# A change to a kernel

A Trainium2 kernel in Tile. Each change is traced through the code before it is run; then its result is given, and at the end why.

## The inputs

The reference program's inputs, by name, type and shape:

~~~text
L0_attn_input_tensor: float32 [8, 512, 256]
L0_attn_ln_gamma: float32 [256]
L0_attn_ln_beta: float32 [256]
L0_attn_W_in: float32 [256, 1160]
L0_attn_b_in: float32 [1160]
L0_attn_A_log: float32 [8]
L0_attn_D_skip: float32 [8]
L0_attn_dt_bias: float32 [8]
L0_attn_W_out: float32 [512, 256]
L0_attn_b_out: float32 [256]
L0_ffn_Wq: float32 [256, 256]
L0_ffn_bq: float32 [256]
L0_ffn_Wk: float32 [256, 256]
L0_ffn_bk: float32 [256]
L0_ffn_Wv: float32 [256, 256]
L0_ffn_bv: float32 [256]
L0_ffn_Wo: float32 [256, 256]
L0_ffn_bo: float32 [256]
L0_ffn_router_w: float32 [256, 1]
L0_ffn_router_b: float32 [1]
L0_ffn_W1: float32 [4, 256, 1024]
L0_ffn_b1: float32 [4, 1024]
L0_ffn_W2: float32 [4, 1024, 256]
L0_ffn_b2: float32 [4, 256]
L0_ffn_ln1_g: float32 [256]
L0_ffn_ln1_b: float32 [256]
L0_ffn_ln2_g: float32 [256]
L0_ffn_ln2_b: float32 [256]
~~~

## The kernel

This version passes the check below. Parts that the changes do not touch are left out, as marked.

~~~python
from contextlib import ExitStack
import concourse.bass as bass
import concourse.tile as tile
from concourse import mybir
from concourse.masks import make_identity, make_upper_triangular, make_lower_triangular
from concourse._compat import with_exitstack
F32 = mybir.dt.float32
FR = mybir.dt.float32r
BF = mybir.dt.bfloat16
I32 = mybir.dt.int32
AF = mybir.ActivationFunctionType
ALU = mybir.AluOpType
AX = mybir.AxisListType
P = 128
DM = 256
KD = DM // P
BATCH = 8
SEQ = 512
NC = SEQ // P
INNER = 512
STATE = 64
MH = 8
MHD = INNER // MH
PROJ = 2 * INNER + 2 * STATE + MH
AH = 16
AD = DM // AH
SLOT = 32
NG = AH * SLOT // P
GH = P // SLOT
NE = 4
DFF = 1024
NF = DFF // P
EPS = 1e-5
R_GAM = 0
R_BET = 2
R_BQ = 4
R_BK = 6
R_BV = 8
R_BIN = 10
R_ALL = 19
@with_exitstack
def mamba_attention_experts(ctx: ExitStack, tc: tile.TileContext, x, ln_g, ln_b, W_in, b_in, A_log, D_skip, dt_bias, W_out,
                            b_out, Wq, bq, Wk, bk, Wv, bv, Wo, bo, router_w, router_b, W1, b1, W2, b2, ln1_g, ln1_b, ln2_g,
                            ln2_b, out):
    nc = tc.nc
    PSUM = bass.MemoryType.PSUM
    cp = ctx.enter_context(tc.tile_pool(name="const", bufs=1))
    small = ctx.enter_context(tc.tile_pool(name="small", bufs=3))
    def const(shape, name, dtype=F32, pool=cp):
        return pool.tile(shape, dtype, tag=name, name=name)
    xv = x.rearrange("b (c p) d -> b p c d", p=P)
    ov = out.rearrange("b (c p) d -> b p c d", p=P)
    orow = out.rearrange("b s d -> (b s) d")
    NT = BATCH * NC + NE - 1
    ystack = ExitStack()
    yp = ystack.enter_context(tc.tile_pool(name="ypool", bufs=1, side="right"))
    Y = [const([P, NC, DM + 1], f"y{b}", pool=yp) for b in range(BATCH)]
    KEY = const([P, BATCH * NC], "KEY")
    ROW = const([P, BATCH * NC], "ROW", I32)
    TE, TE1, TE2, TE3 = (const([1, NT], f"TE{i}", I32) for i in range(4))
    drs = ctx.enter_context(tc.tile_pool(name="d_sorted", bufs=1, space=bass.MemoryType.DRAM))
    SX = drs.tile([NT * P, DM + 1], F32, tag="SX", name="SX")
    def Yx(b):
        return Y[b][:, :, 0:DM]
    ident = const([P, P], "ident")
    make_identity(nc, ident)
    mhalf = const([P, NC], "mhalf")
    nc.gpsimd.memset(mhalf, -0.5)
    col = const([P, R_ALL], "col")
    def bcast(vec, n, name, pool=cp):
        t = const([P, n], name, pool=pool)
        nc.scalar.dma_start(out=t, in_=vec.partition_broadcast(P))
        return t
    g1_bc = bcast(ln1_g, DM, "g1_bc")
    b1_bc = bcast(ln1_b, DM, "b1_bc")
    g2_bc = bcast(ln2_g, DM, "g2_bc")
    rb_bc = bcast(router_b, 1, "rb_bc")
    rw_bc = bcast(router_w.rearrange("d o -> (d o)"), DM, "rw_bc")
    def over_tiles(t):
        return t[:, None, :].to_broadcast([P, NC, DM])
    def moments(src, tag):
        st = small.tile([P, NC, 6], F32, tag="bn_st", name=f"st_{tag}")
        mv = small.tile([P, NC, 2], F32, tag="bn_mv", name=f"mv_{tag}")
        for c in range(NC):
            nc.vector.bn_stats(st[:, c, :], src[:, c, :])
            nc.vector.bn_aggr(mv[:, c, :], st[:, c, :])
        ve = small.tile([P, NC], F32, tag="bn_ve", name=f"ve_{tag}")
        nc.vector.tensor_scalar(ve, mv[:, :, 1], EPS, None, ALU.add)
        rstd = small.tile([P, NC], F32, tag="bn_rs", name=f"rs_{tag}")
        nc.gpsimd.tensor_tensor(rstd, ve, mhalf, ALU.pow)
        return mv, rstd
    def normalize(dst, src, tag):
        mv, rstd = moments(src, tag)
        for c in range(NC):
            nc.vector.tensor_scalar(dst[:, c, :], src[:, c, :], mv[:, c, 0:1], rstd[:, c : c + 1], ALU.subtract, ALU.mult)
    MV = const([P, BATCH, NC, 2], "MV")
# ... lines 97 to 130 stand in the diff
                    r, h, l = raw[:, k, us], hi[:, k, us], lo[:, k, us]
                    if by_head:
                        r = r.rearrange("p (h e) -> p h e", e=AD)
                        h, l = (t.rearrange("p (e h) -> p h e", e=AD) for t in (h, l))
# ... lines 135 to 170 stand in the diff
            nc.vector.scalar_tensor_tensor(dtl[:, k, :], dtw[:, k, :], g, dth[:, k, :], ALU.mult, ALU.subtract)
        SQ = [[const([P, 8, SEQ], f"sq{i}{hf}", BF, pool=wp) for hf in range(2)] for i in range(2)]
        SK = [[const([P, 8, SEQ], f"sk{i}{hf}", BF, pool=wp) for hf in range(2)] for i in range(2)]
        for i in range(2):
            for hf in range(2):
# ... lines 176 to 182 stand in the diff
        for b in range(BATCH):
            nc.gpsimd.iota(Y[b][:, :, DM : DM + 1].bitcast(I32), pattern=[[P, NC], [1, 1]], base=b * SEQ, channel_multiplier=1)
        Vw = [const([P, NC, AH, SLOT], f"Vw{i}", pool=wp) for i in range(2)]
        for v in Vw:
            nc.gpsimd.memset(v, 1.0)
# ... lines 188 to 195 stand in the diff
                    nc.vector.bn_aggr(MV[:, b, c, :], bn[:, c, :])
                ve = small.tile([P, NC], F32, tag="bn_ve", name=f"ve_x{b}")
                nc.vector.tensor_scalar(ve, MV[:, b, :, 1], EPS, None, ALU.add)
                nc.gpsimd.tensor_tensor(RS[:, b, :], ve, mhalf, ALU.pow)
                v2 = small.tile([P, NC], F32, tag="bn_v2", name=f"v2_{b}")
                nc.vector.tensor_tensor(v2, RS[:, b, :], RS[:, b, :], ALU.mult)
                nc.vector.tensor_tensor(v2, v2, MV[:, b, :, 1], ALU.mult)
                nc.vector.tensor_scalar(v2, v2, EPS, None, ALU.add)
# ... lines 204 to 210 stand in the diff
                ps = bank(ps_m, f"ps_t{b}_{k}")
                for c in range(NC):
                    nc.tensor.transpose(ps[:, c * P : (c + 1) * P], Y[b][:, c, k * P : (k + 1) * P], ident)
                hi, lo = st["x"][k]
                nc.scalar.copy(hi, ps)
                nc.vector.tensor_tensor(lo, ps, hi, ALU.subtract)
                if k == KD - 1:
                    nc.gpsimd.tensor_tensor(Yx(b), Yx(b), over_tiles(bo_bc), ALU.add)
            def project(i, hf):
                wh, wl = (Wq2, Wk2)[i]
                ps = bank(ps_m, f"ps_p{b}_{i}_{hf}")
                n = 0
                for k in range(KD):
                    for w, x in ((wh, 0), (wl, 0), (wh, 1)):
# ... lines 225 to 232 stand in the diff
                nc.gpsimd.tensor_tensor(parts[:, 2, :], rest, parts[:, 1, :], ALU.subtract)
                nc.sync.dma_start(out=st["D"][i][:, hf * P : (hf + 1) * P, :].rearrange("x p n -> p x n"), in_=parts)
            def values(cc):
                ps = bank(ps_m, f"ps_v{b}_{cc}")
                for c in range(2):
                    cs = slice((2 * cc + c) * P, (2 * cc + c + 1) * P)
                    n = 0
                    for k in range(KD):
                        for x, w in ((0, 0), (0, 1), (1, 0)):
                            nc.tensor.matmul(ps[:, c * DM : (c + 1) * DM], st["x"][k][x][:, cs], Wv2[w][:, k, :], start=n == 0, stop=n == 3 * KD - 1)
                            n += 1
                nc.scalar.copy(Vw[b % 2][:, 2 * cc : 2 * cc + 2, :, 0:AD], ps.rearrange("p (c h e) -> p c h e", c=2, e=AD))
            def steps():
                ps = bank(ps_m, f"ps_dt{b}")
                for c in range(NC):
                    n = 0
                    for k in range(KD):
                        for x, w in ((0, dth), (0, dtl), (1, dth)):
                            nc.tensor.matmul(ps[:, c * MH : (c + 1) * MH], st["x"][k][x][:, c * P : (c + 1) * P], w[:, k, :],
                                             start=n == 0, stop=n == 3 * KD - 1)
                            n += 1
                d = DTL[:, b * NC : (b + 1) * NC, :]
                nc.vector.tensor_tensor(d, ps[:, 0 : NC * MH].rearrange("p (c h) -> p c h", h=MH),
                                        R2[:, b, :, None].to_broadcast([P, NC, MH]), ALU.mult)
                nc.vector.tensor_tensor(d, d, dtb[:, None, :].to_broadcast([P, NC, MH]), ALU.add)
            def spread(i, hf):
                S = (SQ, SK)[i][b % 2][hf]
                D = st["D"][i][:, hf * P : (hf + 1) * P, :].rearrange("x (e h) n -> x e (h n)", e=AD)
# ... lines 261 to 263 left out
                else:
                    for r, n, x in ((0, 3, 0), (3, 2, 1), (5, 1, 2)):
                        src = D[x : x + 1].to_broadcast([n, AD, 8 * SEQ]) if n > 1 else D[x]
                        nc.sync.dma_start(out=S[16 * r : 16 * (r + n), :, :].rearrange("p h n -> p (h n)"), in_=src)
            return {"norm": norm, "turn": turn, "project": project, "values": values, "steps": steps, "spread": spread}
        def maxima(b):
            mx = [two.tile([P, NC, 8], F32, tag=f"mx{hf}", name=f"mx{b}_{hf}") for hf in range(2)]
            def unit(n):
                h, c = n // 4, n % 4
                ps = bank(ps_a, f"sa{b}_{n}")
                nc.tensor.matmul(ps, SQ[b % 2][h // 8][0:96, h % 8, c * P : (c + 1) * P], SK[b % 2][h // 8][0:96, h % 8, :],
                                 start=True, stop=True)
                nc.vector.tensor_reduce(mx[h // 8][:, c, h % 8 : h % 8 + 1], ps, AX.X, ALU.max, negate=True)
            def finish(hf):
                mp = two.tile([P, NC, 3, 8], BF, tag="mp", name=f"mp{b}_{hf}")
                rest = two.tile([P, NC, 8], F32, tag="mr", name=f"mr{b}_{hf}")
                nc.vector.tensor_copy(mp[:, :, 0, :], mx[hf])
                nc.vector.tensor_tensor(rest, mx[hf], mp[:, :, 0, :], ALU.subtract)
                nc.vector.tensor_copy(mp[:, :, 1, :], rest)
                nc.vector.tensor_tensor(mp[:, :, 2, :], rest, mp[:, :, 1, :], ALU.subtract)
                ps = ps_m.tile([P, 2, 512], BF, tag="bank", name=f"ps_mx{b}_{hf}")
                for c in range(NC):
                    nc.tensor.transpose(ps[0:24, 0, c * P : (c + 1) * P], mp[:, c, :, :].rearrange("p x h -> p (x h)"), identb)
                mt = two.tile([24, SEQ], BF, tag="mt", name=f"mt{b}_{hf}")
                nc.scalar.copy(mt, ps[0:24, 0, :])
                nc.sync.dma_start(out=SQ[b % 2][hf][96:99, :, :], in_=mt)
            return unit, finish
        def outputs(b):
            st = {"N": dr.tile([GH, 2, AD, NG, SEQ], F32, tag="N", name=f"N{b}"), "R": dr.tile([AH, SEQ], F32, tag="R", name=f"R{b}")}
            def scores(g, c):
                ee = three.tile([P, GH, SEQ], F32, tag="ee", name=f"ee{b}_{g}_{c}")
                steps = []
                for j in range(GH):
                    def one_head(j=j):
                        h = 4 * g + j
                        ps = bank(ps_b, f"sb{b}_{g}_{c}_{j}")
                        nc.tensor.matmul(ps, SK[b % 2][h // 8][0:99, h % 8, c * P : (c + 1) * P], SQ[b % 2][h // 8][0:99, h % 8, :],
                                         start=True, stop=True)
                        nc.scalar.activation(ee[:, j, :], ps, AF.Exp)
                    steps.append(one_head)
                return ee, steps
            def av(g, c, ee):
                if c == 0:
                    st["acc"] = bank(ps_v, f"ps_av{b}_{g}")
                acc = st["acc"]
                for j in range(GH):
                    nc.tensor.matmul(acc[j * SLOT : (j + 1) * SLOT, :], Vw[b % 2][:, c, 4 * g + j, :], ee[:, j, :],
                                     start=c == 0, stop=c == NC - 1)
                if c == NC - 1:
                    U = two.tile([P, SEQ], F32, tag="U", name=f"U{b}_{g}")
                    nc.scalar.copy(U, acc)
                    nc.sync.dma_start(out=st["N"].rearrange("j s e g n -> (j s e) g n")[:, g, :], in_=U)
            def divide():
                N, R = st["N"], st["R"]
                st["a"] = one.tile([P, KD, SEQ], F32, tag="at", name=f"at{b}")
                for s in range(2):
                    nc.sync.dma_start(out=st["a"][64 * s : 64 * s + 64, :, :], in_=N[:, 0, :, 2 * s : 2 * s + 2, :])
                den = two.tile([P, 64], F32, tag="den", name=f"den{b}")
                nc.sync.dma_start(out=den, in_=N[:, 1, 0, :, :].rearrange("j g (x n) -> j g x n", x=8))
                nc.vector.reciprocal(den, den)
                nc.sync.dma_start(out=R.rearrange("h (x n) -> (h x) n", x=8), in_=den)
                rb = one.tile([P, KD, SEQ], F32, tag="rb", name=f"rb{b}")
                for s in range(2):
                    for j in range(GH):
                        nc.sync.dma_start(out=rb[64 * s + 16 * j : 64 * s + 16 * j + 16, :, :],
                                          in_=R[4 * j + 2 * s : 4 * j + 2 * s + 2, :].partition_broadcast(16))
                for k in range(KD):
                    nc.gpsimd.tensor_tensor(st["a"][:, k, :], st["a"][:, k, :], rb[:, k, :], ALU.mult)
            def out_proj(cc):
                ps = bank(ps_m, f"ps_wo{b}_{cc}")
                for c in range(2):
                    cs = slice((2 * cc + c) * P, (2 * cc + c + 1) * P)
                    for k in range(KD):
                        nc.tensor.matmul(ps[:, c * DM : (c + 1) * DM], st["a"][:, k, cs], Wo_sb[:, k, :], start=k == 0, stop=k == KD - 1)
                y = Yx(b)[:, 2 * cc : 2 * cc + 2, :]
                nc.vector.tensor_tensor(y, y, ps.rearrange("p (c d) -> p c d", c=2), ALU.add)
            def norm():
# ... lines 341 to 428 stand in the diff
        key = KEY
        nc.vector.tensor_scalar(key, key, rb_bc[:, 0:1], None, ALU.add)
        ki, kf, up = rt([P, N], "ki", I32), rt([P, N], "kf"), rt([P, N], "up")
        nc.vector.tensor_copy(ki, key)
        nc.vector.tensor_copy(kf, ki)
        nc.vector.tensor_tensor(up, kf, key, ALU.is_gt)
        nc.vector.tensor_tensor(kf, kf, up, ALU.subtract)
        nc.vector.tensor_copy(ki, kf)
        nc.vector.tensor_scalar(ki, ki, NE - 1, None, ALU.bitwise_and)
        nc.vector.tensor_copy(kf, ki)
        oh = rt([P, NE, N], "oh")
        for e in range(NE):
            nc.vector.tensor_scalar(oh[:, e, :], kf, float(e), None, ALU.is_equal)
        below = rt([P, P], "below")
        make_upper_triangular(nc, below, val=1.0, diag=False)
        ones = rt([P, P], "ones")
        nc.gpsimd.memset(ones, 1.0)
        ps = ps_r.tile([P, 2 * P], F32, tag="rank", name="ps_rank")
# ... lines 447 to 453 left out
        for i in range(5):
            d, nxt = 1 << i, sums[i % 2]
            nc.vector.tensor_copy(nxt[:, :, 0:d], cur[:, :, 0:d])
            nc.vector.tensor_tensor(nxt[:, :, d:N], cur[:, :, d:N], cur[:, :, 0 : N - d], ALU.add)
            cur = nxt
        ti, tf, base = rt([P, NE], "ti", I32), rt([P, NE], "tf"), rt([P, NE + 1], "base")
        nc.vector.tensor_scalar(tf, cur[:, :, N - 1], float(P - 1), None, ALU.add)
# ... lines 461 to 464 left out
        for e in range(NE):
            nc.vector.tensor_tensor(base[:, e + 1 : e + 2], base[:, e : e + 1], tf[:, e : e + 1], ALU.add)
        row = rt([P, NE, N], "row")
        nc.vector.tensor_tensor(row, cur, count, ALU.subtract)
        nc.vector.tensor_tensor(row, row, ps[:, 0:P].rearrange("p (e t) -> p e t", e=NE), ALU.add)
        nc.vector.scalar_tensor_tensor(row, base[:, 0:NE, None].to_broadcast([P, NE, N]), float(P), row, ALU.mult, ALU.add)
        nc.vector.tensor_tensor(row, row, oh, ALU.mult)
        rowf = rt([P, N], "rowf")
        nc.vector.tensor_tensor(row[:, 0:2, :], row[:, 0:2, :], row[:, 2:4, :], ALU.add)
        nc.vector.tensor_tensor(rowf, row[:, 0, :], row[:, 1, :], ALU.add)
        nc.vector.tensor_copy(ROW, rowf)
        it, te, ge = rt([1, NT], "it"), rt([1, NT], "te"), rt([1, NT], "ge")
        nc.gpsimd.iota(TE, pattern=[[1, NT]], base=0, channel_multiplier=0)
        nc.vector.tensor_copy(it, TE)
        nc.vector.tensor_scalar(te, it, base[0:1, 1:2], None, ALU.is_ge)
        for e in (2, 3):
            nc.vector.tensor_scalar(ge, it, base[0:1, e : e + 1], None, ALU.is_ge)
            nc.vector.tensor_tensor(te, te, ge, ALU.add)
        nc.vector.tensor_copy(TE, te)
        nc.vector.tensor_scalar(TE2, te, float(DM), None, ALU.mult)
        nc.vector.tensor_scalar(TE1, te, float(DFF), None, ALU.mult)
        nc.vector.tensor_scalar(TE3, te, float(DFF * KD), None, ALU.mult)
        for b in range(BATCH):
            for c in range(NC):
                t = b * NC + c
# ... lines 490 to 549 stand in the diff
        NW = PROJ - MH
        NTL = NW // P
        raw = const([P, KD, NW], "W_raw", pool=one)
        nc.sync.dma_start(out=raw, in_=W_in.rearrange("(k p) n -> p k n", p=P)[:, :, 0:NW])
        W_out_sb = const([P, INNER // P, DM], "W_out_sb", pool=wp)
        nc.sync.dma_start(out=W_out_sb, in_=W_out.rearrange("(k p) n -> p k n", p=P))
# ... lines 556 to 562 stand in the diff
            nc.vector.scalar_tensor_tensor(Wl[:, k, :], raw[:, k, :], g, Wh[:, k, :], ALU.mult, ALU.subtract)
        ps = bank(ps_mm, "ps_bias")
        for t in range(NTL):
            for k in range(KD):
                nc.tensor.matmul(ps[:, t : t + 1], raw[:, k, t * P : (t + 1) * P], col[:, R_BET + k : R_BET + k + 1],
                                 start=k == 0, stop=k == KD - 1)
        bias = const([P, NTL], "bias", pool=wp)
        nc.vector.tensor_tensor(bias, ps[:, 0:NTL], col[:, R_BIN : R_BIN + NTL], ALU.add)
        TN = BATCH * NC
        mean, r1 = MV.rearrange("p b c t -> p (b c) t")[:, :, 0], RS.rearrange("p b c -> p (b c)")
        r12, s1, s2 = (const([P, TN], s, pool=wp) for s in ("r12", "s1", "s2"))
        nc.vector.tensor_tensor(r12, r1, R2.rearrange("p b c -> p (b c)"), ALU.mult)
        nc.vector.tensor_scalar(s1, r1, 1.0, None, ALU.add)
        nc.vector.tensor_tensor(s2, r1, mean, ALU.mult)
        KE = 82
        neg = const([64, 64], "neg", pool=one)
        make_lower_triangular(nc, neg, val=-1e30, diag=False)
        d16 = const([P, MH], "d16", pool=one)
        nc.vector.tensor_tensor(d16, ident[:, 64:72], ident[:, 72:80], ALU.add)
        ER = [const([P, MH, 64], f"ER{i}", FR, pool=wp) for i in range(6)]
        sel = const([P, 1], "sel", pool=one)
        nc.vector.tensor_tensor(sel, ident[:, 80:81], ident[:, 81:82], ALU.add)
        LE = [const([P, NC, 2, P], f"LE{i}", FR, pool=wp) for i in range(2)]
        SL = [const([P, NC, 2, STATE], f"SL{i}", pool=wp) for i in range(2)]
        for t in ER:
            nc.vector.tensor_copy(t[64:128], d16[64:128, :, None].to_broadcast([64, MH, 64]))
            nc.vector.tensor_copy(t[0:64], neg[:, None, :].to_broadcast([64, MH, 64]))
        for t in LE:
            nc.vector.tensor_copy(t.rearrange("p c u s -> p (c u s)"), sel.to_broadcast([P, NC * 2 * P]))
            for c in range(NC):
                nc.vector.tensor_copy(t[0:64, c, 0, 0:64], ident[0:64, 0:64])
                nc.vector.tensor_copy(t[0:64, c, 1, 64:128], ident[0:64, 0:64])
        for t in SL:
            for c in range(NC):
                nc.gpsimd.tensor_copy(t[64:128, c, 0, :], ident[64:128, 64:128])
                nc.gpsimd.tensor_copy(t[0:64, c, 1, :], ident[0:64, 0:64])
        D_bc = bcast(D_skip, MH, "D_bc", one)
        dcol = const([P, 4], "dcol", pool=wp)
        for u in range(2):
            nc.vector.tensor_copy(dcol[64 * u : 64 * u + 64, :], D_bc[64 * u : 64 * u + 64, u::2])
        st = {b: {} for b in range(BATCH)}
        def load(b):
            s = st[b]
            xt = two.tile([P, NC, DM], F32, tag="x", name=f"x{b}")
            nc.sync.dma_start(out=xt, in_=xv[b])
            s["xh"] = one.tile([P, NC, DM], F32, tag="xh", name=f"xh{b}")
            s["xr"] = two.tile([P, NC, DM], F32, tag="xr", name=f"xr{b}")
            for c in range(NC):
                t = b * NC + c
                nc.vector.tensor_scalar(s["xh"][:, c, :], xt[:, c, :], mean[:, t : t + 1], r12[:, t : t + 1], ALU.subtract, ALU.mult)
                nc.vector.tensor_scalar(s["xr"][:, c, :], xt[:, c, :], s1[:, t : t + 1], s2[:, t : t + 1], ALU.mult, ALU.subtract)
            nc.gpsimd.tensor_tensor(s["xr"], s["xr"], over_tiles(ob_bc), ALU.add)
            src = DLOG[1].rearrange("x (t h) s -> x h t s", h=MH)[:, :, b * NC : (b + 1) * NC, :]
            for x in range(2):
                for u in range(2):
                    us = slice(64 * u, 64 * u + 64)
                    nc.sync.dma_start(out=LE[b % 2][64 + 8 * x : 72 + 8 * x, :, u, us].bitcast(F32), in_=src[x, :, :, us])
        def turn(b, k):
            s = st[b]
            ps = bank(ps_mm, f"ps_u{b}_{k}")
            for c in range(NC):
                nc.tensor.transpose(ps[:, c * P : (c + 1) * P], s["xh"][:, c, k * P : (k + 1) * P], ident)
            hi, lo = (one.tile([P, SEQ], FR, tag=f"u{i}{k}", name=f"u{i}{k}_{b}") for i in "hl")
            nc.scalar.copy(hi, ps)
            nc.vector.tensor_tensor(lo, ps, hi, ALU.subtract)
            s["u", k] = hi, lo
        def project(b, t):
            s = st[b]
            ps = bank(ps_mm, f"ps_p{b}_{t}")
            i = 0
            for k in range(KD):
                hi, lo = s["u", k]
                for w, u in ((Wh, hi), (Wl, hi), (Wh, lo)):
# ... lines 636 to 638 left out
            if t < 4:
                if t == 0:
                    s["z"] = two.tile([P, 4, SEQ], F32, tag="z", name=f"z{b}")
                nc.scalar.activation(s["z"][:, t, :], ps, AF.Identity, bias=bc)
            elif t < 8:
                if t == 4:
                    s["xs"] = two.tile([P, 4, SEQ], F32, tag="xs", name=f"xs{b}")
# ... lines 646 to 660 left out
        def xtok(b, c):
# ... lines 662 to 669 left out
            s["xd", c] = two.tile([P, 4, P], F32, tag="xd", name=f"xd{b}_{c}")
            nc.gpsimd.tensor_tensor(s["xd", c], s["xs"][:, :, c * P : (c + 1) * P],
                                    dcol[:, :, None].to_broadcast([P, 4, P]), ALU.mult)
        cnt = [0]
        def decay(b, i):
# ... lines 675 to 692 left out
        def step(b, i):
# ... lines 694 to 696 left out
            xh, mm, ed = s["XH", i], s["m", i], s["ed", i]
# ... lines 698 to 750 left out
    with ExitStack() as p2:
        wp = p2.enter_context(tc.tile_pool(name="w2", bufs=1, reuse_waits='tile'))
        two = p2.enter_context(tc.tile_pool(name="e_two", bufs=2, reuse_waits='tile'))
        three = p2.enter_context(tc.tile_pool(name="e_three", bufs=3, reuse_waits='tile'))
        ps_h = p2.enter_context(tc.tile_pool(name="ps_h", bufs=3, reuse_waits='tile', space=PSUM))
        ps_y = p2.enter_context(tc.tile_pool(name="ps_y", bufs=2, reuse_waits='tile', space=PSUM))
        ps_t = p2.enter_context(tc.tile_pool(name="ps_t", bufs=3, reuse_waits='tile', space=PSUM))
        def bank(pool, name):
            return pool.tile([P, 512], F32, tag="bank", name=name)
        def split_weights(name, view, rows):
            hi = const([P, NE, rows * (DFF * KD // rows)], f"{name}_h", FR, pool=wp)
            lo = const([P, NE, rows * (DFF * KD // rows)], f"{name}_l", FR, pool=wp)
            for e in range(NE):
                raw = two.tile([P, DFF * KD], F32, tag="raw", name=f"{name}_raw{e}")
# ... lines 765 to 776 left out
        def load(t):
# ... lines 778 to 782 left out
            xh = two.tile([P, DM], FR, tag="xh", name=f"xh{t}")
            xl = two.tile([P, DM], FR, tag="xl", name=f"xl{t}")
# ... lines 785 to 801 left out
        def turn(t, h):
            hh = two.tile([P, DFF], FR, tag="hh", name=f"hh{t}")
            hl = two.tile([P, DFF], FR, tag="hl", name=f"hl{t}")
# ... lines 805 to 813 left out
        def second(t, xs, hh, hl, off):
# ... lines 815 to 825 left out
            st = small.tile([P, 6], F32, tag="e_st", name=f"st_e{t}")
# ... lines 827 to 837 left out
        xs, xh, xl = load(0)
        h, off = first(0, xs, xh, xl)
        for t in range(NT):
            if t + 1 < NT:
                nxt = load(t + 1)
            hh, hl = turn(t, h)
# ... lines 844 to 853 left out
def kernel(**inputs):
# ... lines 855 to 858 left out
    arrays, args = {}, []
    for name in _INS:
        a = _np.ascontiguousarray(inputs[name])
        arrays[f"in_{name}_dram"] = a
        args.append(nc.dram_tensor(f"in_{name}_dram", a.shape, mybir.dt.from_np(a.dtype), kind="ExternalInput").ap())
    for i, (shape, dtype) in enumerate(_OUTS):
        dt = mybir.dt.from_np(_np.dtype(dtype))
        args.append(nc.dram_tensor(f"out_{i}_dram", shape, dt, kind="ExternalOutput").ap())
# ... lines 867 to 871 left out
~~~

## The check

Each version is built for the chip and then run in the instruction-level simulator with its race detector on. The run must end, and the outputs must be finite and agree with the reference within bounds. A version can fail by a data race, a semaphore race, a deadlock, NaN or inf, wrong values, a read of memory that it has not written, or a refusal by the build. The simulator fills memory that was never written with NaN and refuses most reads of bytes that still belong to an earlier tile. Tile gives a tile its slot at its first write; tiles of one tag take their slots in the order in which the code first writes them, while other ready work may be reordered; a deadlock over slots is found when the kernel is built.

## Change 1, to the kernel above

~~~diff
--- before.py
+++ after.py
@@ -97,34 +97,34 @@
     RS = const([P, BATCH, NC], "RS")
     R2 = const([P, BATCH, NC], "R2")
     DTL = const([P, BATCH * NC, MH], "DTL")
+    DLOG = [drs.tile([2, BATCH * NC * MH, P], F32, tag=f"DLOG{i}", name=f"DLOG{i}") for i in range(2)]
     with ExitStack() as p1:
-        wp = p1.enter_context(tc.tile_pool(name="aw", bufs=1))
+        ew = p1.enter_context(tc.tile_pool(name="a_ew", bufs=1))
+        eone = p1.enter_context(tc.tile_pool(name="a_eone", bufs=1))
+        etwo = p1.enter_context(tc.tile_pool(name="a_etwo", bufs=2))
+        wp = p1.enter_context(tc.tile_pool(name="a_w", bufs=1))
         one = p1.enter_context(tc.tile_pool(name="a_one", bufs=1))
         two = p1.enter_context(tc.tile_pool(name="a_two", bufs=2))
         three = p1.enter_context(tc.tile_pool(name="a_three", bufs=3))
         dr = p1.enter_context(tc.tile_pool(name="a_dram", bufs=2, space=bass.MemoryType.DRAM))
-        ps_a = p1.enter_context(tc.tile_pool(name="ps_a", bufs=2, space=PSUM))
+        ps_a = p1.enter_context(tc.tile_pool(name="ps_a", bufs=3, space=PSUM))
         ps_b = p1.enter_context(tc.tile_pool(name="ps_b", bufs=2, space=PSUM))
-        ps_v = p1.enter_context(tc.tile_pool(name="ps_v", bufs=2, space=PSUM))
+        ps_v = p1.enter_context(tc.tile_pool(name="ps_v", bufs=1, space=PSUM))
         ps_m = p1.enter_context(tc.tile_pool(name="ps_m", bufs=2, space=PSUM))
         def bank(pool, name):
             return pool.tile([P, 512], F32, tag="bank", name=name)
-        rows = two.tile([R_ALL, P], F32, tag="k1", name="rows")
-        nc.gpsimd.memset(rows, 0.0)
-        nc.scalar.dma_start(out=rows[R_GAM : R_GAM + KD, :], in_=ln_g.rearrange("(k p) -> k p", p=P))
-        nc.scalar.dma_start(out=rows[R_BET : R_BET + KD, :], in_=ln_b.rearrange("(k p) -> k p", p=P))
-        nc.scalar.dma_start(out=rows[R_BIN : R_BIN + PROJ // P, :], in_=b_in[0 : PROJ - MH].rearrange("(k p) -> k p", p=P))
-        for r0, vec in ((R_BQ, bq), (R_BK, bk)):
-            for k in range(KD):
-                nc.scalar.dma_start(out=rows[r0 + k : r0 + k + 1, :],
-                                    in_=vec[k * P : (k + 1) * P].rearrange("(h e) -> e h", e=AD))
-        nc.scalar.dma_start(out=rows[R_BV : R_BV + KD, :].rearrange("k (s x) -> k s x", s=2),
-                            in_=bv.rearrange("(s k x) -> k s x", s=2, k=KD))
-        def split_weight(w, name, scale=1.0, by_head=False):
-            raw = two.tile([P, KD, DM], F32, tag="raw", name=f"raw_{name}")
+        def load_x(b):
+            t = etwo.tile([P, NC, DM], F32, tag="x", name=f"x{b}")
+            nc.sync.dma_start(out=t, in_=xv[b])
+            return t
+        first_x = load_x(0)
+        def raw_weight(w, name):
+            raw = etwo.tile([P, KD, DM], F32, tag="raw", name=f"raw_{name}")
             nc.sync.dma_start(out=raw, in_=w.rearrange("(k p) n -> p k n", p=P))
-            hi = const([P, KD, DM], f"{name}_h", FR, pool=wp)
-            lo = const([P, KD, DM], f"{name}_l", FR, pool=wp)
+            return raw
+        def split_weight(raw, name, scale=1.0, by_head=False):
+            hi = const([P, KD, DM], f"{name}_h", FR, pool=ew)
+            lo = const([P, KD, DM], f"{name}_l", FR, pool=ew)
             for k in range(KD):
                 for u in range(2):
                     us = slice(u * P, (u + 1) * P)
@@ -135,36 +135,48 @@
                     nc.scalar.activation(h, r, AF.Copy, scale=scale)
                     nc.vector.scalar_tensor_tensor(l, r, scale, h, ALU.mult, ALU.subtract)
             return hi, lo
-        Wq2 = split_weight(Wq, "Wq", AD**-0.5, True)
-        Wk2 = split_weight(Wk, "Wk", 1.0, True)
-        Wv2 = split_weight(Wv, "Wv")
+        raw_q, raw_k = raw_weight(Wq, "Wq"), raw_weight(Wk, "Wk")
+        rows = const([R_ALL, P], "rows", pool=ew)
+        for r0, vec in ((R_BQ, bq), (R_BK, bk)):
+            for k in range(KD):
+                nc.scalar.dma_start(out=rows[r0 + k : r0 + k + 1, :],
+                                    in_=vec[k * P : (k + 1) * P].rearrange("(h e) -> e h", e=AD))
+        nc.scalar.dma_start(out=rows[R_GAM : R_GAM + KD, :], in_=ln_g.rearrange("(k p) -> k p", p=P))
+        nc.scalar.dma_start(out=rows[R_BET : R_BET + KD, :], in_=ln_b.rearrange("(k p) -> k p", p=P))
+        nc.scalar.dma_start(out=rows[R_BIN : R_BIN + PROJ // P, :], in_=b_in[0 : PROJ - MH].rearrange("(k p) -> k p", p=P))
+        nc.scalar.dma_start(out=rows[R_BV : R_BV + KD, :].rearrange("k (s x) -> k s x", s=2),
+                            in_=bv.rearrange("(s k x) -> k s x", s=2, k=KD))
+        ps = bank(ps_m, "ps_col")
+        nc.tensor.transpose(ps[:, 0:R_ALL], rows, ident[0:R_ALL, 0:R_ALL])
+        nc.vector.tensor_copy(col, ps[:, 0:R_ALL])
+        nc.vector.tensor_scalar(col[:, R_BQ : R_BQ + KD], col[:, R_BQ : R_BQ + KD], AD**-0.5, None, ALU.mult)
+        Wq2 = split_weight(raw_q, "Wq", AD**-0.5, True)
+        Wk2 = split_weight(raw_k, "Wk", 1.0, True)
+        Wv2 = split_weight(raw_weight(Wv, "Wv"), "Wv")
         Wo_sb = const([P, KD, DM], "Wo_sb", pool=wp)
         Wo_v = Wo.rearrange("(s k j e) n -> s j e k n", s=2, k=KD, j=GH)
         for s in range(2):
             nc.sync.dma_start(out=Wo_sb[64 * s : 64 * s + 64, :, :], in_=Wo_v[s])
         bo_bc = bcast(bo, DM, "bo_bc", wp)
-        dtw = const([P, KD, MH], "dtw", pool=wp)
+        dtw = const([P, KD, MH], "dtw", pool=ew)
         nc.sync.dma_start(out=dtw, in_=W_in.rearrange("(k p) n -> p k n", p=P)[:, :, PROJ - MH : PROJ])
-        dtb = bcast(b_in[PROJ - MH : PROJ], MH, "dtb", wp)
-        dtb2 = bcast(dt_bias, MH, "dtb2", wp)
-        ps = bank(ps_m, "ps_col")
-        nc.tensor.transpose(ps[:, 0:R_ALL], rows, ident[0:R_ALL, 0:R_ALL])
-        nc.vector.tensor_copy(col, ps[:, 0:R_ALL])
-        nc.vector.tensor_scalar(col[:, R_BQ : R_BQ + KD], col[:, R_BQ : R_BQ + KD], AD**-0.5, None, ALU.mult)
-        bvr = two.tile([P, KD, P], F32, tag="raw", name="bvr")
+        dtb = bcast(b_in[PROJ - MH : PROJ], MH, "dtb", ew)
+        dtb2 = bcast(dt_bias, MH, "dtb2", ew)
+        A_bc = bcast(A_log, MH, "A_bc", ew)
+        bvr = etwo.tile([P, KD, P], F32, tag="raw", name="bvr")
         nc.vector.tensor_copy(bvr, col[:, R_BV : R_BV + KD, None].to_broadcast([P, KD, P]))
         ps = bank(ps_m, "ps_bo")
         for k in range(KD):
             nc.tensor.matmul(ps[:, 0:DM], bvr[:, k, :], Wo_sb[:, k, :], start=k == 0, stop=k == KD - 1)
         nc.vector.tensor_tensor(bo_bc, bo_bc, ps[:, 0:DM], ALU.add)
-        dtr = two.tile([P, KD, P], F32, tag="raw", name="dtr")
+        dtr = etwo.tile([P, KD, P], F32, tag="raw", name="dtr")
         nc.vector.tensor_copy(dtr, col[:, R_BET : R_BET + KD, None].to_broadcast([P, KD, P]))
         ps = bank(ps_m, "ps_dtb")
         for k in range(KD):
             nc.tensor.matmul(ps[:, 0:MH], dtr[:, k, :], dtw[:, k, :], start=k == 0, stop=k == KD - 1)
         nc.vector.tensor_tensor(dtb, dtb, dtb2, ALU.add)
         nc.vector.tensor_tensor(dtb, dtb, ps[:, 0:MH], ALU.add)
-        dth, dtl = (const([P, KD, MH], f"dt{s}", FR, pool=wp) for s in "hl")
+        dth, dtl = (const([P, KD, MH], f"dt{s}", FR, pool=ew) for s in "hl")
         for k in range(KD):
             g = col[:, R_GAM + k : R_GAM + k + 1]
             nc.scalar.activation(dth[:, k, :], dtw[:, k, :], AF.Copy, scale=g)
@@ -176,7 +188,7 @@
                 nc.gpsimd.memset(SK[i][hf][96:128, :, :], 1.0)
         identb = const([P, P], "identb", BF, pool=wp)
         nc.vector.tensor_copy(identb, ident)
-        zrow = const([P, DM + 1], "zrow", pool=wp)
+        zrow = etwo.tile([P, DM + 1], F32, tag="raw", name="zrow")
         nc.gpsimd.memset(zrow, 0.0)
         nc.gpsimd.memset(zrow[:, DM : DM + 1].bitcast(I32), 1 << 20)
         nc.sync.dma_start(out=SX.rearrange("(t p) d -> p t d", p=P), in_=zrow[:, None, :].to_broadcast([P, NT, DM + 1]))
@@ -188,8 +200,7 @@
         def prepare(b):
             st = {}
             def norm():
-                x = two.tile([P, NC, DM], F32, tag="x", name=f"x{b}")
-                nc.sync.dma_start(out=x, in_=xv[b])
+                x = load_x(b) if b else first_x
                 bn = small.tile([P, NC, 6], F32, tag="bn_st", name=f"st_x{b}")
                 for c in range(NC):
                     nc.vector.bn_stats(bn[:, c, :], x[:, c, :])
@@ -204,7 +215,7 @@
                 nc.gpsimd.tensor_tensor(R2[:, b, :], v2, mhalf, ALU.pow)
                 for c in range(NC):
                     nc.vector.tensor_scalar(Yx(b)[:, c, :], x[:, c, :], MV[:, b, c, 0:1], RS[:, b, c : c + 1], ALU.subtract, ALU.mult)
-                st["x"] = [(one.tile([P, SEQ], FR, tag=f"xh{k}", name=f"xh{b}_{k}"), one.tile([P, SEQ], FR, tag=f"xl{k}", name=f"xl{b}_{k}"))
+                st["x"] = [(eone.tile([P, SEQ], FR, tag=f"xh{k}", name=f"xh{b}_{k}"), eone.tile([P, SEQ], FR, tag=f"xl{k}", name=f"xl{b}_{k}"))
                            for k in range(KD)]
                 st["D"] = [dr.tile([3, DM, SEQ], BF, tag=f"D{i}", name=f"D{b}_{i}") for i in range(2)]
             def turn(k):
@@ -225,8 +236,8 @@
                         nc.tensor.matmul(ps, w[:, k, hf * P : (hf + 1) * P], st["x"][k][x], start=n == 0, stop=n == 3 * KD - 1)
                         n += 1
                 r = (R_BQ, R_BK)[i] + hf
-                parts = two.tile([P, 3, SEQ], BF, tag="qp", name=f"qp{b}_{i}_{hf}")
-                rest = two.tile([P, SEQ], F32, tag="qr", name=f"qr{b}_{i}_{hf}")
+                parts = etwo.tile([P, 3, SEQ], BF, tag="qp", name=f"qp{b}_{i}_{hf}")
+                rest = etwo.tile([P, SEQ], F32, tag="qr", name=f"qr{b}_{i}_{hf}")
                 nc.scalar.activation(parts[:, 0, :], ps, AF.Identity, bias=col[:, r : r + 1])
                 nc.vector.scalar_tensor_tensor(rest, ps, col[:, r : r + 1], parts[:, 0, :], ALU.add, ALU.subtract)
                 nc.scalar.copy(parts[:, 1, :], rest)
@@ -341,88 +352,106 @@
                 normalize(Yx(b), Yx(b), f"a{b}")
                 nc.gpsimd.tensor_tensor(Yx(b), Yx(b), over_tiles(g1_bc), ALU.mult)
                 nc.gpsimd.tensor_tensor(Yx(b), Yx(b), over_tiles(b1_bc), ALU.add)
-                prod = two.tile([P, DM], F32, tag="raw", name=f"prod{b}")
+                prod = one.tile([P, DM], F32, tag="prod", name=f"prod{b}")
                 for c in range(NC):
                     nc.vector.scalar_tensor_tensor(prod, Yx(b)[:, c, :], 1.0, rw_bc, ALU.mult, ALU.mult,
                                                    accum_out=KEY[:, b * NC + c : b * NC + c + 1])
             return {"scores": scores, "av": av, "divide": divide, "out_proj": out_proj, "norm": norm}
-        def run_prepare(b, which):
-            p = PREP[b]
-            if which == 0:
-                p["norm"]()
-            elif which in (1, 2):
-                p["turn"](which - 1)
-            elif which in (3, 4, 5, 6):
-                i, hf = ((0, 0), (1, 0), (0, 1), (1, 1))[which - 3]
-                p["project"](i, hf)
-            elif which in (7, 8):
-                p["values"](which - 7)
-                if which == 8:
-                    p["steps"]()
-            elif which in (9, 10):
+        def decays():
+            TM = BATCH * NC * MH
+            nc.scalar.activation(A_bc, A_bc, AF.Exp)
+            nc.vector.tensor_scalar(A_bc, A_bc, -1.0, None, ALU.mult)
+            triU = etwo.tile([P, P], F32, tag="raw", name="triU")
+            make_upper_triangular(nc, triU, val=1.0, diag=True)
+            nc.gpsimd.memset(triU[0:64, 64:128], 0.0)
+            xd = DTL.rearrange("p t h -> p (t h)")
+            pair = [etwo.tile([P, NC, TM], F32, tag="x", name=f"decay{i}") for i in range(2)]
+            n, e, u, d = (pair[0][:, i, :] for i in range(4))
+            m, ln, a = (pair[1][:, i, :] for i in range(3))
+            nc.vector.scalar_tensor_tensor(n, xd, -1.0, xd, ALU.mult, ALU.min)
+            nc.scalar.activation(e, n, AF.Exp)
+            nc.vector.tensor_scalar(u, e, 1.0, None, ALU.add)
+            nc.vector.tensor_scalar(d, u, -1.0, None, ALU.add)
+            nc.vector.tensor_scalar(m, d, 0.0, None, ALU.is_equal)
+            nc.scalar.activation(ln, u, AF.Ln)
+            nc.vector.tensor_tensor(ln, ln, m, ALU.add)
+            nc.vector.tensor_tensor(d, d, m, ALU.add)
+            nc.vector.reciprocal(d, d)
+            nc.vector.tensor_tensor(ln, ln, d, ALU.mult)
+            nc.vector.tensor_tensor(ln, ln, e, ALU.mult)
+            nc.vector.scalar_tensor_tensor(u, xd, 0.0, ln, ALU.max, ALU.add)
+            nc.vector.tensor_tensor(a.rearrange("p (t h) -> p t h", h=MH), u.rearrange("p (t h) -> p t h", h=MH),
+                                    A_bc[:, None, :].to_broadcast([P, BATCH * NC, MH]), ALU.mult)
+            nc.vector.tensor_scalar(u, u, 1e-38, None, ALU.max)
+            nc.scalar.activation(ln, u, AF.Ln)
+            parts = [etwo.tile([P, 2, 2, P], FR, tag="qp", name=f"dpart{i}") for i in range(2)]
+            for g in range(2):
+                gs = slice(g * P, (g + 1) * P)
+                ps = bank(ps_m, f"ps_d{g}")
+                nc.tensor.matmul(ps[:, 0:P], a[:, gs], triU, start=True, stop=True)
+                nc.tensor.transpose(ps[:, P : 2 * P], ln[:, gs], ident)
+                own = etwo.tile([P, 2, P], F32, tag="qr", name=f"own{g}")
+                nc.vector.tensor_copy(own[:, 0, :], ps[:, 0:P])
+                nc.vector.tensor_tensor(own[:, 1, :], ps[:, P : 2 * P], own[:, 0, :], ALU.subtract)
                 for i in range(2):
-                    p["spread"](i, which - 9)
-        PREP = {b: prepare(b) for b in range(BATCH)}
-        OUTP = {}
-        for which in range(11):
-            run_prepare(0, which)
-        for which in range(7):
-            run_prepare(1, which)
-        unit, finish = maxima(0)
-        for n in range(64):
-            unit(n)
-            if n == 31:
-                finish(0)
-        finish(1)
-        for which in range(9, 11):
-            run_prepare(1, which)
-        for which in range(7, 9):
-            run_prepare(1, which)
+                    nc.scalar.copy(parts[i][:, 0, g, :], own[:, i, :])
+                    nc.vector.tensor_tensor(parts[i][:, 1, g, :], own[:, i, :], parts[i][:, 0, g, :], ALU.subtract)
+            for i in range(2):
+                for x in range(2):
+                    nc.sync.dma_start(out=DLOG[i][x].rearrange("(g r) t -> r g t", g=2), in_=parts[i][:, x, :, :].bitcast(F32))
+        PREP = [prepare(b) for b in range(BATCH)]
+        OUTP = [outputs(b) for b in range(BATCH)]
+        MAXP = [maxima(b) for b in range(BATCH)]
+        NGR = BATCH * NG
+        LAG = 3
+        todo = {}
+        def at(s, f, *args):
+            todo.setdefault(max(s, -LAG), []).append(lambda: f(*args))
         for b in range(BATCH):
-            o = OUTP[b] = outputs(b)
-            unit, finish = maxima(b + 1) if b + 1 < BATCH else (None, None)
-            todo = {}
-            if b + 2 < BATCH:
-                for which in range(7):
-                    todo.setdefault(1 + which, []).append(lambda w=which: run_prepare(b + 2, w))
-                todo.setdefault(8, []).append(lambda: run_prepare(b + 2, 9))
-                todo.setdefault(16, []).append(lambda: run_prepare(b + 2, 10))
-                for w in (7, 8):
-                    todo.setdefault(16, []).append(lambda w=w: run_prepare(b + 2, w))
-            if b:
-                po = OUTP[b - 1]
-                todo.setdefault(0, []).append(po["divide"])
-                todo.setdefault(9, []).append(lambda: po["out_proj"](0))
-                todo.setdefault(10, []).append(lambda: po["out_proj"](1))
-                todo.setdefault(11, []).append(po["norm"])
-            prev = None
-            for i in range(16):
-                for f in todo.get(i, []):
-                    f()
-                g, c = i // 4, i % 4
-                ee, steps = o["scores"](g, c)
+            p, o, s0 = PREP[b], OUTP[b], NG * b
+            at(s0 - 8, p["norm"])
+            at(s0 - 8, p["turn"], 0)
+            at(s0 - 8, p["turn"], 1)
+            at(s0 - 7, p["project"], 0, 0)
+            at(s0 - 7, p["project"], 1, 0)
+            at(s0 - 6, p["spread"], 0, 0)
+            at(s0 - 6, p["spread"], 1, 0)
+            at(s0 - 6, p["project"], 0, 1)
+            at(s0 - 6, p["project"], 1, 1)
+            at(s0 - 4, p["values"], 0)
+            at(s0 - 4, p["spread"], 0, 1)
+            at(s0 - 4, p["spread"], 1, 1)
+            at(s0 - 4, p["values"], 1)
+            at(s0 - 4, p["steps"])
+            if b == BATCH - 1:
+                at(s0 - 3, decays)
+            at(s0 + 4, o["divide"])
+            at(s0 + 5, o["out_proj"], 0)
+            at(s0 + 6, o["out_proj"], 1)
+            at(s0 + 6, o["norm"])
+        prev = None
+        for s in range(-LAG, NGR + 3):
+            for f in todo.get(s, []):
+                f()
+            ag = s + LAG
+            for c in range(NC):
+                if 0 <= s < NGR:
+                    ee, steps = OUTP[s // NG]["scores"](s % NG, c)
                 for j in range(GH):
-                    steps[j]()
-                    if unit is not None:
-                        unit(4 * i + j)
+                    if 0 <= s < NGR:
+                        steps[j]()
+                    if ag < NGR:
+                        MAXP[ag // NG][0](16 * (ag % NG) + 4 * c + j)
                 if prev is not None:
-                    o["av"](*prev)
-                prev = (g, c, ee)
-                if unit is not None and i == 7:
-                    finish(0)
-            o["av"](*prev)
-            if unit is not None:
-                finish(1)
-            for f in todo.get(16, []):
-                f()
-        o = OUTP[BATCH - 1]
-        o["divide"]()
-        o["out_proj"](0)
-        o["out_proj"](1)
-        o["norm"]()
+                    OUTP[prev[0]]["av"](*prev[1:])
+                    prev = None
+                if 0 <= s < NGR:
+                    prev = (s // NG, s % NG, c, ee)
+            if ag < NGR and ag % 2:
+                MAXP[ag // NG][1]((ag % NG) // 2)
     with ExitStack() as pr:
-        rp = pr.enter_context(tc.tile_pool(name="route", bufs=1))
-        ps_r = pr.enter_context(tc.tile_pool(name="ps_r", bufs=1, space=PSUM))
+        rp = pr.enter_context(tc.tile_pool(name="route", bufs=1, side="right", reuse_waits="tile"))
+        ps_r = pr.enter_context(tc.tile_pool(name="ps_r", bufs=1, space=PSUM, side="right", reuse_waits="tile"))
         N = BATCH * NC
         def rt(shape, name, dtype=F32):
             return const(shape, f"r_{name}", dtype, pool=rp)
@@ -490,60 +519,12 @@
                 nc.gpsimd.indirect_dma_start(out=SX[:, :], out_offset=bass.IndirectOffsetOnAxis(ap=ROW[:, t : t + 1], axis=0),
                                              in_=Y[b][:, c, :], in_offset=None)
     ystack.close()
-    drl = ctx.enter_context(tc.tile_pool(name="d_decay", bufs=1, space=bass.MemoryType.DRAM))
-    DLOG = [drl.tile([2, BATCH * NC * MH, P], F32, tag=f"DLOG{i}", name=f"DLOG{i}") for i in range(2)]
-    with ExitStack() as pd:
-        dp = pd.enter_context(tc.tile_pool(name="decay", bufs=1, reuse_waits="tile"))
-        ps_d = pd.enter_context(tc.tile_pool(name="ps_d", bufs=2, space=PSUM, reuse_waits="tile"))
-        TM = BATCH * NC * MH
-        def dtile(name, dtype=F32, shape=None):
-            return const(shape or [P, TM], f"d_{name}", dtype, pool=dp)
-        A_bc = bcast(A_log, MH, "A_bc", dp)
-        nc.scalar.activation(A_bc, A_bc, AF.Exp)
-        nc.vector.tensor_scalar(A_bc, A_bc, -1.0, None, ALU.mult)
-        triU = dtile("triU", shape=[P, P])
-        make_upper_triangular(nc, triU, val=1.0, diag=True)
-        nc.gpsimd.memset(triU[0:64, 64:128], 0.0)
-        xd = DTL.rearrange("p t h -> p (t h)")
-        n, e, u, d, m, ln = (dtile(s) for s in ("n", "e", "u", "d", "m", "ln"))
-        nc.vector.scalar_tensor_tensor(n, xd, -1.0, xd, ALU.mult, ALU.min)
-        nc.scalar.activation(e, n, AF.Exp)
-        nc.vector.tensor_scalar(u, e, 1.0, None, ALU.add)
-        nc.vector.tensor_scalar(d, u, -1.0, None, ALU.add)
-        nc.vector.tensor_scalar(m, d, 0.0, None, ALU.is_equal)
-        nc.scalar.activation(ln, u, AF.Ln)
-        nc.vector.tensor_tensor(ln, ln, m, ALU.add)
-        nc.vector.tensor_tensor(d, d, m, ALU.add)
-        nc.vector.reciprocal(d, d)
-        nc.vector.tensor_tensor(ln, ln, d, ALU.mult)
-        nc.vector.tensor_tensor(ln, ln, e, ALU.mult)
-        nc.vector.scalar_tensor_tensor(u, xd, 0.0, ln, ALU.max, ALU.add)
-        a = dtile("a")
-        nc.vector.tensor_tensor(a.rearrange("p (t h) -> p t h", h=MH), u.rearrange("p (t h) -> p t h", h=MH),
-                                A_bc[:, None, :].to_broadcast([P, BATCH * NC, MH]), ALU.mult)
-        nc.vector.tensor_scalar(u, u, 1e-38, None, ALU.max)
-        nc.scalar.activation(ln, u, AF.Ln)
-        parts = [dtile(f"part{i}", FR, [P, 2, 2, P]) for i in range(2)]
-        for g in range(2):
-            gs = slice(g * P, (g + 1) * P)
-            ps = ps_d.tile([P, 2, P], F32, tag="d", name=f"ps_d{g}")
-            nc.tensor.matmul(ps[:, 0, :], a[:, gs], triU, start=True, stop=True)
-            nc.tensor.transpose(ps[:, 1, :], ln[:, gs], ident)
-            own = dtile(f"own{g}", shape=[P, 2, P])
-            nc.vector.tensor_copy(own[:, 0, :], ps[:, 0, :])
-            nc.vector.tensor_tensor(own[:, 1, :], ps[:, 1, :], own[:, 0, :], ALU.subtract)
-            for i in range(2):
-                nc.scalar.copy(parts[i][:, 0, g, :], own[:, i, :])
-                nc.vector.tensor_tensor(parts[i][:, 1, g, :], own[:, i, :], parts[i][:, 0, g, :], ALU.subtract)
-        for i in range(2):
-            for x in range(2):
-                nc.sync.dma_start(out=DLOG[i][x].rearrange("(g r) t -> r g t", g=2), in_=parts[i][:, x, :, :].bitcast(F32))
     with ExitStack() as p1:
         def sb(name, bufs):
             return p1.enter_context(tc.tile_pool(name=name, bufs=bufs, reuse_waits="tile"))
         def psum(name, bufs):
             return p1.enter_context(tc.tile_pool(name=name, bufs=bufs, space=PSUM, reuse_waits="tile"))
-        wp, one, two, three, five = sb("b_w", 1), sb("b_one", 1), sb("b_two", 2), sb("b_three", 3), sb("b_five", 5)
+        ew, one, wp, two, three, five = sb("b_ew", 1), sb("b_one", 1), sb("b_w", 1), sb("b_two", 2), sb("b_three", 3), sb("b_five", 5)
         ps_mm, ps_e, ps_g, ps_y, ps_s = psum("ps_mm", 3), psum("ps_e", 2), psum("ps_g", 1), psum("ps_y", 1), psum("ps_s", 1)
         def bank(pool, name):
             return pool.tile([P, 512], F32, tag="bank", name=name)
@@ -556,7 +537,7 @@
         ob_bc = bcast(b_out, DM, "ob_bc", wp)
         l2_bc = bcast(ln2_b, DM, "l2_bc", one)
         nc.vector.tensor_tensor(ob_bc, ob_bc, l2_bc, ALU.add)
-        Wh, Wl = (const([P, KD, NW], f"W_in_{s}", FR, pool=wp) for s in "hl")
+        Wh, Wl = (const([P, KD, NW], f"W_in_{s}", FR, pool=ew) for s in "hl")
         for k in range(KD):
             g = col[:, R_GAM + k : R_GAM + k + 1]
             nc.scalar.activation(Wh[:, k, :], raw[:, k, :], AF.Copy, scale=g)
~~~

### Trace

1. Inventory of the diff, in order.
- Constants: `DLOG` moves into pool `drs`. Pools `a_ew`, `a_eone`, `a_etwo` appear and `aw` is renamed. PSUM `ps_a` goes 2→3 and `ps_v` 2→1.
- Weights: `rows` leaves tag `k1` for a constant and loses its memset; `load_x`/`raw_weight` are split out; `ps_col` moves ahead of the splits; `A_bc` moves here.
- `zrow` becomes a `raw` tile in `etwo`.
- `norm` uses `first_x` for b=0; `xh`/`xl` go to `eone`; `qp`/`qr` go to `etwo`; `prod` gets its own tag in `one`.
- `decays()` replaces the later decay block, on tags `x`, `raw`, `qp`, `qr` and `ps_m`.
- The per-batch loop becomes one schedule: `todo` keyed by group step s, `LAG = 3`, `prev` carried over batches.
- `route`/`ps_r` move to the right side; Mamba pools get `b_ew` and a new order.

2. `rows` without its memset. `PROJ` = 1024+128+8 = 1160, so `PROJ // P` = 9. The DMAs write rows 0–1, 2–3, 4–5, 6–7, 8–9 and 10–18. That is all 19 of `R_ALL`, each 128 wide, and `b_in[0:1152]` is 9·128. The transpose reads only written bytes.

3. PSUM: 3+2+1+2 = 8 banks of 2 KiB, the whole of the 16 KiB per partition that the Trainium skill gives. With one `ps_v` slot, `acc` of group g is copied to `U` at c=3 before group g+1 first writes it at c=0. The slot frees without a cycle.

4. Rotating tags. `raw` (2 slots) runs Wq, Wk, Wv, bvr, dtr, zrow, triU. Wq and Wk are both loaded, then both split, before Wv is written, and no more than two are needed together. `x` runs x0..x7, then `decay0`, `decay1`. [P,4,256] F32 is 4096 bytes, the same as x. `pair[1]` index 3 is not written and not read. `dpart0/1` fill both `qp` slots after the last projection of b=7. No slot is asked for while its holder waits on a later tile.

5. `decays` order. It sits at s0−3 = 25 for b=7; `steps` of b=7 is at 24. All of `DTL` is written by then. `A_bc` is loaded at setup. `triU` is a [P,P] F32 matmul operand as before, and `ln` and `a` are F32. `ps_d{g}` uses columns 0:128 by matmul, then 128:256 by transpose, with no open accumulation. This closes at `at(s0 - 3, decays)`.

6. `xh`/`xl` with one buffer. Batch b reads them last in `values`/`steps` at s0−4. Batch b+1 has `norm` and `turn` at (s0+4)−8 = s0−4 as well. The build loop appends batch b's entries first, so the reads stand ahead. For the clamped start, b=0 puts everything at −3, in its own order, before b=1's `norm`, `turn` and first projections. Order holds.

7. `SQ`/`SK` by parity. Half 0 of batch b is spread at s0−6; batch b−2 uses half 0 in groups 0–1, at s0−8 and s0−7. Half 1 is spread at s0−4; groups 2–3 of b−2 ran at s0−6 and s0−5. Maxima run at ag = s+3. Batch b's units run at s0−3..s0, and `finish(0)` falls at s0−2, `finish(1)` at s0. Scores of half 1 start at s0+2. These score matmuls are issued in their own c trip, so nothing lags.

8. The `av` calls do lag. The body is `for f in todo.get(s, []): f()`, then for each c: scores, `OUTP[prev[0]]["av"](*prev[1:])`, then `prev = (s // NG, s % NG, c, ee)`. By hand:
- s=0: c=0 no av; c=1 does av(0,0,c=0); c=3 does av(0,0,c=2); `prev` is (0,0,3).
- s=3: at c=3 it does av(0,3,c=2), leaving `prev` = (0,3,3,ee).
- s=4: the `todo` list runs first, and only then does c=0 call av(0,3,c=3).

Which `todo` entries at s=4 need that last av? That is the question for the next two steps.

9. `at(s0 + 4, o["divide"])` with b=0 is s=4. `divide` issues `in_=N[:, 0, :, 2 * s : 2 * s + 2, :]`; its s=1 trip reads g = 2 and 3. It also reads `N[:, 1, 0, :, :]`, all four g, into `den`. Who writes `N[..., g=3, :]`? Only the DMA in `av`, under `if c == NC - 1`, for g=3. That is av(0,3,c=3), traced after `divide`. Nothing else has written that quarter of `N0`. Tile tracks accesses in the order traced: the later U store is ordered after the read, never before it. No schedule can cure this. In the old loop `o["av"](*prev)` closed the batch before the next batch's entry 0 called `divide`.

The consequence is followed on: `den` rows for g=3 carry unwritten bytes to `reciprocal`, `R`, `rb` and the product, then `out_proj`. At b=7, s=32, the same order holds.

10. `values` at s0−4. For b=2 this is s=4 too. It writes `Vw[0][:, 0:4, :, 0:AD]` through both calls, ahead of av(0,3,c=3), which reads `Vw[0][:, 3, 12..15, :]`. Batch 0's last chunk for heads 12–15 is thus multiplied by batch 2's values. This is a second fault, finite but wrong, repeated for every b up to 5. The old loop ran entry 16 after the closing av.

11. Remaining places. `out_proj` at s0+5 and s0+6 and `norm` at s0+6 follow `divide`; the final range reaches s=34 = 28+6, so all run. `route` stands above `ypool` on the right and is left before `ystack.close()`. `DLOG` is written in `decays`, before the Mamba loads read it. Space growth is small (`prod` 1 KiB, `rows` against the dropped `k1`, `zrow` removed), and the total cannot be formed from the printed lines.

12. Weighing. Two order faults stem from the one-trip lag of `prev`. The `N` read in step 9 comes first and is certain: for batch 0 the g=3 quarter was never written when `divide` loads it. It would be reported as an unwritten read, or, if only the NaN filling is noticed, as NaN downstream. The `Vw` overwrite is certain too but only alters values. No race is expected, since Tile orders conflicting accesses as traced, and no deadlock, since steps 3 and 4 find no slot cycle. The forecast is a read of memory not yet written.

Verdict before the run: it reads memory that it has not written, or goes out of bounds (chance of passing: 3 in 100).

### Result

The version produced NaN or inf.

~~~text
NonfiniteError: N0_253 has 32768 nan elements, 50%
~~~

## Trying a fix

Step 9 found this: `N0_253` is batch 0's `N`, and the s=1 load in `divide` takes 65536 elements, whose g=3 half is the 32768 NaN. The repair must run the carried `av` before `todo` at batch edges; that also cures step 10's `Vw` overwrite.

~~~diff
--- before.py
+++ after.py
@@ -432,4 +432,7 @@
         prev = None
         for s in range(-LAG, NGR + 3):
+            if prev is not None and s % NG == 0:
+                OUTP[prev[0]]["av"](*prev[1:])
+                prev = None
             for f in todo.get(s, []):
                 f()
~~~

At s=4, 8, ..., 32 the last `av` of the finished batch now stores g=3 before `divide` loads `N`, and reads `Vw` before `values` replaces it. Clearing `prev` prevents a second call at c=0. No tile or byte is added, and the one `ps_v` slot frees through `U` as before. The remaining risk is a fault that the NaN hid, in `decays` or in the pools moved to the right side. Chance of passing: 88 in 100.

The patched version passed the check.

The pass confirms that closing the carried `av` ahead of `todo` at batch edges is enough; the patched version was not run on a chip. The patch cures both order faults of the trace, though the `Vw` half was never run alone. It gives up the one-trip lag at each batch edge and keeps the rest of the change. Moving `divide`, `out_proj`, `norm`, `values`, `steps` and `decays` one step later, with a longer range, would be another place to mend, but `turn` would have to move with them: `xh` and `xl` have one buffer, and batch b+1's `turn` would otherwise stand ahead of batch b's `values` and `steps`, which still read them.

## Why change 1 failed

The rule follows from the order of the code and from the check's statement that unwritten memory is NaN: a store traced after a read cannot feed it. Before the change, the closing `o["av"](*prev)` ran ahead of the next batch's `divide` and of entry 16. A chip would be harmed too: `divide` would use whatever the DRAM held (not run).

The trace in hindsight. The cause was right, but the forecast kind was not. Steps 8 and 9 decided it by tracing `prev` across s=3 and s=4. Step 12, "The forecast is a read of memory not yet written", is false as to kind: the report is NaN, the alternative that the same step mentioned, though found in `N0` itself and not downstream.

The results settle that batch 0's g=3 was unwritten when it was loaded. They do not test step 10's `Vw` fault alone, which the code supports for b=0 to 5; the patched version lacks it, because the carried `av` is traced before `values` at s=4.

Step 11 could form no space total from the printed lines; the pass shows that the patched version fits.

To carry over. When per-batch loops are merged into one schedule with a deferred call carried in `prev`, trace the step after each batch's last group and check that the deferred call comes before every scheduled reader of its result and every write that replaces its inputs.
